# A change to a kernel

A Trainium2 kernel in raw Bass for eight cores. Each change is traced through the code before it is run; then its result is given, and at the end why.

## The inputs

From the reference program:

~~~python
kernel_name = 'mk_seq_preln_d1_jaxref_1024_f6c294'
def setup_inputs(seed: int = 0):
    np.random.seed(seed)
    _w = jnp.asarray
    def _L0_attn_setup():
        import jax, jax.numpy as jnp
        import numpy as np
        B, S, D, G = (2, 2048, 1024, 8)
        key = jax.random.key(seed)
        ks = jax.random.split(key, 7)
        w = 0.02
        return {'hidden_states': jax.random.normal(ks[0], (B, S, D), jnp.float32), 'Wq': jax.random.normal(ks[1], (D, D), jnp.float32) * w, 'bq': jax.random.normal(ks[2], (D,), jnp.float32) * w, 'Wk': jax.random.normal(ks[3], (D, D), jnp.float32) * w, 'bk': jax.random.normal(ks[4], (D,), jnp.float32) * w, 'Wv': jax.random.normal(ks[5], (D, D), jnp.float32) * w, 'bv': jax.random.normal(ks[6], (D,), jnp.float32) * w}
    _L0_attn_in = _L0_attn_setup()
    def _L0_ffn_setup():
        import jax, jax.numpy as jnp
        import numpy as np
        DIM = 1024
        def _reference_tuple_inner(x, W_r, W_k, W_v, mu_r, mu_k):
            B, T, C = x.shape
            x_prev = jnp.concatenate([jnp.zeros((B, 1, C), x.dtype), x[:, :-1, :]], axis=1)
            xr = mu_r * x + (1.0 - mu_r) * x_prev
            xk = mu_k * x + (1.0 - mu_k) * x_prev
            r = jax.nn.sigmoid(jnp.einsum('btc,dc->btd', xr, W_r))
            k = jnp.einsum('btc,dc->btd', xk, W_k)
            k_act = jnp.square(jax.nn.relu(k))
            out = r * jnp.einsum('btc,dc->btd', k_act, W_v)
            new_state = x[:, -1, :]
            return (out, new_state)
        key = jax.random.key(seed)
        ks = jax.random.split(key, 6)
        B, T, C = (8, 2048, DIM)
        x = jax.random.normal(ks[0], (B, T, C), dtype=jnp.float32)
        s = 1.0 / np.sqrt(C)
        W_r = jax.random.uniform(ks[1], (C, C), jnp.float32, -s, s)
        W_k = jax.random.uniform(ks[2], (C, C), jnp.float32, -s, s)
        W_v = jax.random.uniform(ks[3], (C, C), jnp.float32, -s, s)
        mu_r = jax.random.uniform(ks[4], (C,), jnp.float32)
        mu_k = jax.random.uniform(ks[5], (C,), jnp.float32)
        return {'x': x, 'W_r': W_r, 'W_k': W_k, 'W_v': W_v, 'mu_r': mu_r, 'mu_k': mu_k}
    _L0_ffn_in = _L0_ffn_setup()
    _d = {
        "L0_attn_hidden_states": _L0_attn_in["hidden_states"],
        "L0_attn_Wq": _L0_attn_in["Wq"],
        "L0_attn_bq": _L0_attn_in["bq"],
        "L0_attn_Wk": _L0_attn_in["Wk"],
        "L0_attn_bk": _L0_attn_in["bk"],
        "L0_attn_Wv": _L0_attn_in["Wv"],
        "L0_attn_bv": _L0_attn_in["bv"],
        "L0_ffn_W_r": _L0_ffn_in["W_r"],
        "L0_ffn_W_k": _L0_ffn_in["W_k"],
        "L0_ffn_W_v": _L0_ffn_in["W_v"],
        "L0_ffn_mu_r": _L0_ffn_in["mu_r"],
        "L0_ffn_mu_k": _L0_ffn_in["mu_k"],
    }
    _x0 = _d["L0_attn_hidden_states"]
    _d["L0_attn_hidden_states"] = jax.random.normal(jax.random.fold_in(jax.random.key(seed), 1), (4, 4096, 1024), dtype=_x0.dtype)
    del _x0
    return _d
~~~

## The kernel

This version passes the check below. Parts that the changes do not touch are left out, as marked.

~~~python
import numpy as np
import ml_dtypes
import concourse.bass as bass
import concourse.mybir as mybir
from concourse.bass_utils import run_bass_kernel_spmd
F32 = mybir.dt.float32
BF16 = mybir.dt.bfloat16
I32 = mybir.dt.int32
AF = mybir.ActivationFunctionType
OP = mybir.AluOpType
AX = mybir.AxisListType
D = 1024
T = 4096
NH = 8
EPS = 1e-5
W = 228
NSL = 9
NQ = W * NSL
GW = NH * W
NBLK = 4
KPB = 8
SEGS = NBLK * NSL
NIT = SEGS * KPB
NB = NIT // 4
LAG = 10
# ... lines 26 to 62 stand in the diff
    nc = bass.Bass("TRN2", target_bir_lowering=False)
    x_h = nc.dram_tensor("x", [T, D], F32, kind="ExternalInput")
    wq_h = nc.dram_tensor("wq", [256, 4096], F32, kind="ExternalInput")
    wk_h = nc.dram_tensor("wk", [256, 4096], F32, kind="ExternalInput")
# ... lines 67 to 69 left out
    bv_h = nc.dram_tensor("bvrow", [1, D], F32, kind="ExternalInput")
    ident_h = nc.dram_tensor("ident", [128, 128], BF16, kind="ExternalInput")
    identf_h = nc.dram_tensor("identf", [128, 128], F32, kind="ExternalInput")
    out_h = nc.dram_tensor("out", [2048, D], F32, kind="ExternalOutput")
    qd = nc.dram_tensor("qd", [128, NH * NQ], BF16)
    ctxd = nc.dram_tensor("ctxd", [128, NSL * GW], F32)
    wfd = [nc.dram_tensor("wfd%d" % i, [D, D], BF16) for i in range(3)]
    x_rows = x_h.ap()
    def at(name, cols, dt, off):
        return nc.alloc_sbuf_tensor_at(name, [128, cols], dt, offset=off)
    c0 = [BASE]
    def const(name, cols, dt):
        size = cols * (2 if dt == BF16 else 4)
        t = at(name, cols, dt, c0[0])
        c0[0] += (size + 31) // 32 * 32
        assert c0[0] <= KV0
# ... lines 86 to 93 stand in the diff
    veps = const("veps", 4, F32)
    rstd = const("rstd", 4, F32)
    nbias = const("nbias", 4, F32)
    mhalf = const("mhalf", 1, F32)
    epsb = const("epsb", 1, F32)
    fr = const("fr", 32, F32)
    frs = const("frs", 32, F32)
    frp = const("frp", 32, F32)
    expo = const("expo", 32, F32)
    bnd = const("bnd", 32, F32)
    xq4 = const("xq4", 8 * 16, BF16)
    flag = const("flag", 8, I32)
# ... lines 106 to 108 left out
    vN = [at("vN%d" % i, KPB * D, BF16, KV0 + 32768 * i + 16384) for i in range(2)]
    wk = at("wk", 8 * D, BF16, WK0)
    wv = at("wv", 8 * D, BF16, WV0)
    wq = at("wq", 8 * D, BF16, KV0 + 49152)
# ... lines 113 to 125 stand in the diff
    gram = [at("gram%d" % i, D, BF16, A0 + 16384 + 2048 * i) for i in range(2)]
    gsq = [at("gsq%d" % i, D, F32, A0 + 24576 + 4096 * i) for i in range(2)]
# ... lines 128 to 138 stand in the diff
    xn2 = [at("xn2_%d" % i, D, BF16, XN0 + 2048 * i) for i in range(2)]
    xT = [at("xT%d" % i, 2048, BF16, o) for i, o in enumerate((KV0 + 24576, EG0 + 8192))]
    pT = [at("pT%d" % i, 2048, BF16, o) for i, o in enumerate((KV0 + 28672, EG0 + 12288))]
    kact = [at("kact%d" % i, 2048, BF16, EG0 + 16384 + 4096 * i) for i in range(2)]
# ... lines 143 to 147 left out
    ps = nc.alloc_psum_tensor("ps", [128, 4096], F32)
    def bank(i, n=512):
        return ps[:, i * 512:i * 512 + n]
# ... lines 151 to 156 left out
    def psap(off, dims):
        return bass.AP(ps, off, [[4096, 128]] + dims)
    def sem(name):
        return nc.alloc_semaphore("k_" + name)
    d_cst, d_bv, d_mini = sem("d_cst"), sem("d_bv"), sem("d_mini")
    d_xs = [sem("d_xs%d" % i) for i in range(8)]
    d_w = [sem("d_w%d" % i) for i in range(6)]
    d_x = [sem("d_x%d" % i) for i in range(2)]
    d_tr = [sem("d_tr%d" % i) for i in range(2)]
    d_qe = [sem("d_qe%d" % i) for i in range(8)]
# ... lines 167 to 173 stand in the diff
    d_xl = [sem("d_xl%d" % i) for i in range(7)]
    d_out = [sem("d_out%d" % i) for i in range(6)]
# ... lines 176 to 182 stand in the diff
    s_d1, s_d2, s_dn, s_ln, s_rc = sem("d1"), sem("d2"), sem("den"), sem("ln"), sem("recip")
    s_pr, s_ea, s_ed = sem("prob"), sem("evact"), sem("evdve")
    s_ct, s_x1, s_nb, s_nm, s_t2, s_te = (sem("cturn"), sem("x1"), sem("nbias"), sem("norm2"),
                                          sem("turn2"), sem("turn2ev"))
# ... lines 187 to 206 stand in the diff
            stats_at[p], root_at[p + 1], norm_at[p + 2] = [4 * c + 2 * half], [4 * c + 2 * half], [4 * c + 2 * half]
    tiles = ["H"] + list(range(16))
    row0 = {t: (0 if t == "H" else 1 + 128 * t) for t in tiles}
# ... lines 210 to 218 left out
    def fbank_free(e, kind, c, i):
        n = f_at[kind, c, i]
        if n >= 5:
            k2, c2, i2 = fseq[n - 5]
            if k2 == "K":
                e.wait_ge(s_rl, c2 * 8 + i2 + 1)
            elif k2 == "R":
                e.wait_ge(s_sg, c2 * 4 + i2 + 1)
# ... lines 227 to 234 stand in the diff
    def pe_program(e):
        def begin(key):
            u = use[key]
            if u >= 2:
                e.wait_ge(s_dr, u - 1)
            return 2 * (u % 2)
        def turn(t):
# ... lines 242 to 249 left out
            r.then_inc(s_fill, 1)
# ... lines 251 to 254 left out
        def inputs_ready(c):
            if c < 2:
                e.wait_ge(s_dr, use["T", 4 * c + 3] + 1)
            else:
                e.wait_ge(d_tr[c % 2], 64 * (c // 2))
        def unit(kind, c, i, b):
            x = xnT[c % 2]
# ... lines 262 to 274 stand in the diff
                for cj in range(8):
                    r = e.matmul(bank(b), w[:, cj * D + i * 128:cj * D + i * 128 + 128],
                                 x[:, cj * 512:cj * 512 + 512], start=(cj == 0), stop=(cj == 7))
            return r
        def pair(kind, c, p):
            b = begin((kind, c, p))
            inputs_ready(c)
            unit(kind, c, 2 * p, b).then_inc(s_half, 1)
            unit(kind, c, 2 * p + 1, b + 1).then_inc(s_fill, 1)
        def mini_queries():
            b = begin(("QM",))
            e.wait_ge(s_dr, use["T", 8] + 1)
# ... lines 287 to 292 left out
            r.then_inc(s_fill, 1)
# ... lines 294 to 304 left out
        def gram_squares(a):
# ... lines 306 to 312 left out
            r.then_inc(s_fill, 1)
        def sum_squares():
            b = begin(("O",))
            e.wait_ge(s_fr, 4)
            e.matmul(bank(b, 32), ones[:], fr[:], start=True, stop=True).then_inc(s_fill, 1)
        for key in start:
# ... lines 319 to 327 left out
                mini_queries()
            else:
                pair(*key)
# ... lines 331 to 363 stand in the diff
            r.then_inc(s_cx, 1)
        for n in range(NIT):
            m = n - LAG
# ... lines 367 to 374 left out
                ctx(m, 0)
                ctx(m, 1)
            else:
# ... lines 378 to 388 stand in the diff
                e.wait_ge(d_ci[i % 3], 32 * (i // 3 + 1))
# ... lines 390 to 396 stand in the diff
        def turn2(t):
            i = order[t]
# ... lines 399 to 414 left out
        def r_u(c, i):
            b, cp, tt, dh = fbank("R", c, i), c % 2, i // 2, i % 2
# ... lines 417 to 424 left out
        def v_u(c, i):
            b, cp, tt, dh = fbank("V", c, i), c % 2, i // 2, i % 2
# ... lines 427 to 430 left out
            for dj in range(8):
                r = e.matmul(bank(b), kact[cp][:, dj * 256 + tt * 128:dj * 256 + tt * 128 + 128],
                             wvT[:, dj * D + dh * 512:dj * D + dh * 512 + 512], start=(dj == 0), stop=(dj == 7))
            r.then_inc(s_vu, 1)
        for j in range(LAG):
# ... lines 436 to 441 stand in the diff
                ctx_turn(0)
            if j == 7:
# ... lines 444 to 461 left out
    def act_program(e):
        def cast(k):
            w = (wk, wq, wv)[k // 2]
            e.wait_ge(d_w[k], 16)
            e.activation(ap(w, 4 * D + (k % 2) * 512, [[D, 4], [1, 512]]),
                         ap(stage[k], 4 * 512, [[512, 4], [1, 512]]), AF.Copy).then_inc(s_wa, 1)
        def drain_of(key):
            u = use[key]
            e.wait_ge(s_fill, u + 1)
            return 2 * (u % 2)
# ... lines 472 to 481 stand in the diff
                    e.wait_ge(s_qc, i + 1)
                return e.activation(qse[i][:], bank(b), AF.Identity, bias=cvec[:, i:i + 1])
            if c == 3 or i >= 2:
                e.wait_ge(d_qt[i % 2], 16 * (4 * (c - 2) + i // 2))
            return e.activation(qst[i % 2][:], bank(b), AF.Identity, bias=cvec[:, i:i + 1])
        def pair_evict(kind, c, p):
            b = 2 * (use[kind, c, p] % 2)
            e.wait_ge(s_half, pair_no[kind, c, p] + 1)
            r = unit_evict(kind, c, 2 * p, b)
            if kind == "Q":
# ... lines 492 to 498 stand in the diff
        e.wait_ge(d_cst, 48)
        for key in start:
            if key[0] == "T":
                b, t = drain_of(key), key[1]
                if t == 8:
                    e.activation(xq4[:], bank16(b)[:, 0:128], AF.Copy).then_inc(s_dr, 1)
                else:
                    e.activation(ap(xnT[t // 4], (t % 4) * 128, [[512, 8], [1, 128]]), bank16(b)[:, 0:1024],
                                 AF.Copy).then_inc(s_dr, 1)
            elif key[0] == "G":
                b = drain_of(key)
                e.activation(gram[key[1]][:], ps[:, b * 512:b * 512 + 1024], AF.Copy).then_inc(s_dr, 1)
            elif key[0] == "GG":
                b = drain_of(key)
                e.activation(gsq[key[1]][:], ps[:, b * 512:b * 512 + 1024], AF.Square).then_inc(s_dr, 1)
            elif key[0] == "O":
                b = drain_of(key)
                e.activation(frs[:], bank(b, 32), AF.Copy).then_inc(s_dr, 1)
            elif key[0] == "QM":
                b = drain_of(key)
# ... lines 519 to 521 left out
                r.then_inc(s_dr, 1)
            else:
                pair_evict(*key)
            if key in cast_after:
# ... lines 526 to 534 stand in the diff
                    e.wait_ge(s_wd, 6)
# ... lines 536 to 546 stand in the diff
            def recip(b):
                e.wait_ge(s_ln, b + 1)
                if b >= 2:
                    e.wait_ge(s_pr, 2 * (b - 2) + 2)
                e.activation(rr[b % 2][:], den[b % 2][:], AF.Exp, scale=-1.0).then_inc(s_rc, 1)
            def evacuate(s):
                e.wait_ge(s_cx, 2 * (KPB * s + KPB - 1) + 1)
                if 0 < s <= NSL:
# ... lines 555 to 561 stand in the diff
                e.activation(veps[:, 0:2], ap(mv, 2 * (t % 4) + 1, [[2, 2]]), AF.Ln,
                             bias=epsb[:, 0:1]).then_inc(s_lv, 1)
                e.wait_ge(s_lv, k + 1)
                e.activation(rstd[:, t % 4:t % 4 + 2], veps[:, 0:2], AF.Exp, scale=-0.5).then_inc(s_ra, 1)
            for n in range(NIT + 1):
                m, b, j = n - LAG, n // 4, n % 4
                if n >= NIT:
                    if n == NIT:
# ... lines 570 to 588 stand in the diff
        e.wait_ge(s_flag, 1)
        over = e.alloc_register("over_scalar")
        e.reg_load(over, flag[0:1, 0:1])
# ... lines 592 to 595 left out
        def norm2(t):
            i = order[t]
            sl = i % 4
# ... lines 599 to 601 left out
            e.activation(xn2[i % 2][:], x1[xslot[t]][:], AF.Identity,
                         bias=nbias[:, sl:sl + 1], scale=rstd[:, sl:sl + 1]).then_inc(s_nm, 1)
        def turn2_evict(t):
            i = order[t]
            e.wait_ge(s_t2, i + 1)
            if t == "H":
                e.activation(ap(pT[0], 0, [[256, 8]]), cols16(2)[:, :, 0], AF.Identity,
                             scale=cvec[:, 32:33]).then_inc(s_te, 1)
# ... lines 610 to 637 left out
        def sigm(c, i):
            tt, dh = i // 2, i % 2
# ... lines 640 to 666 left out
    def dve_program(e):
        def stats(src, n, rows=128):
            sl = n % 4
# ... lines 670 to 673 left out
        def aggr(n, sl, rows=128):
            s4 = n % 4
            e.bn_aggr(mv[0:rows, sl * 2:sl * 2 + 2], bn12[0:rows, s4 * 12:s4 * 12 + 12]).then_inc(s_mv, 1)
        def norm(dst, src, sl, rows=128):
            e.tensor_scalar(dst[0:rows, :], src[0:rows, :], mv[0:rows, sl * 2:sl * 2 + 1],
                            rstd[0:rows, sl:sl + 1], op0=OP.subtract, op1=OP.mult).then_inc(s_xn, 1)
# ... lines 680 to 690 left out
        def first_norm(t):
            e.wait_ge(s_rs, t + 1)
            if t >= 2:
                e.wait_ge(s_dr, use["T", t - 2] + 1)
            norm(xn[t % 2], xs[t], t % 4)
# ... lines 696 to 702 stand in the diff
        for t in range(4):
            if t + 1 < 4:
# ... lines 705 to 717 left out
        e.wait_ge(s_dr, use["T", 6] + 1)
        norm(xn[0], xt[0], 0, 16)
        cast(1)
        cast(2)
        e.wait_ge(d_cst, 48)
# ... lines 723 to 735 stand in the diff
            else:
                e.wait_ge(s_dr, use["Q", 0, i // 2] + 1)
            e.tensor_copy(ap(qsl, i * W, [[GW, 2], [1, W]]), ap(qse[i], 0, [[W, 2], [1, W]])).then_inc(s_qc, 1)
# ... lines 739 to 744 left out
        for a in range(2):
            e.wait_ge(s_dr, use["GG", a] + 1)
            e.tensor_reduce(fr[:, 8 * a:8 * a + 8], ap(gsq[a], 0, [[128, 8], [1, 128]]), axis=AX.X,
                            op=OP.add).then_inc(s_fr, 1)
        e.wait_ge(s_pw, 1)
        e.scalar_tensor_tensor(bnd[:, 0:16], frp[:, 0:16], 32.0, frp[:, 16:32],
                               op0=OP.mult, op1=OP.add).then_inc(s_fr, 1)
        e.wait_ge(s_fr, 5)
        e.tensor_tensor(bnd[:, 16:24], bnd[:, 0:8], bnd[:, 8:16], op=OP.mult).then_inc(s_fr, 1)
        e.wait_ge(s_fr, 6)
        e.tensor_reduce(bnd[:, 24:25], bnd[:, 16:24], axis=AX.X, op=OP.max).then_inc(s_fr, 1)
        e.wait_ge(s_fr, 7)
        e.tensor_scalar(flag[:, 0:1], bnd[:, 24:25], SCORE_LIMIT, None, op0=OP.is_gt).then_inc(s_flag, 1)
# ... lines 758 to 764 stand in the diff
                                op=OP.max).then_inc(s_gd, 1)
                e.wait_ge(s_gd, 2 * n + 1)
                e.tensor_tensor(both, both, ap(mtree, 0, [[0, 4], [0, 2], [1, W]]),
                                op=OP.subtract).then_inc(s_gd, 1)
# ... lines 769 to 788 stand in the diff
                e.wait_ge(s_rc, b + 1)
                e.tensor_tensor(dst, dst, ap(rr[b % 2], h * 2 * W, [[W, 2], [0, 8], [1, W]]),
                                op=OP.mult).then_inc(s_pr, 1)
            def evacuate(s):
                e.wait_ge(s_cx, 2 * (KPB * s + KPB - 1) + 2)
                if 0 < s <= NSL:
# ... lines 795 to 801 stand in the diff
                    stats(xt[k], t + k + 1)
                    if t >= 12:
# ... lines 804 to 811 left out
            for n in range(NIT + 7):
                b, j = n // 4, n % 4
                if safe and n < NIT:
# ... lines 815 to 823 stand in the diff
                    pair_stats(t)
                for t in norm_at.get(n, []):
# ... lines 826 to 831 stand in the diff
        over = e.alloc_register("over_vector")
        e.reg_load(over, flag[0:1, 0:1])
# ... lines 834 to 837 left out
        def add2(t):
# ... lines 839 to 842 left out
            e.tensor_tensor(xx[:], ps[:, 0:1024], xx[:], op=OP.add).then_inc(s_x1, 1)
# ... lines 844 to 848 left out
        def nbias2(t):
            i = order[t]
            sl = i % 4
# ... lines 852 to 879 left out
        def v_out(c, i):
            tt, dh, t = i // 2, i % 2, 2 * c + i // 2
# ... lines 882 to 884 left out
            if t >= 1:
                e.wait_ge(s_fin, 2 * (t - 1) + dh + 1)
            e.tensor_tensor(ft[dh][:], bank(fbank("V", c, i)), rsb[tt][:, dh * 512:(dh + 1) * 512],
                            op=OP.mult).then_inc(s_ml, 1)
            if dh == 1:
                xx = x1[xslot[t]]
                e.wait_ge(s_ml, n)
                e.tensor_tensor(xx[:, 0:512], xx[:, 0:512], ft[0][:], op=OP.add).then_inc(s_fin, 1)
                e.wait_ge(s_ml, n + 1)
                e.tensor_tensor(xx[:, 512:1024], xx[:, 512:1024], ft[1][:], op=OP.add).then_inc(s_fin, 1)
        add2("H")
        add2(0)
        add2(1)
# ... lines 898 to 904 stand in the diff
        add2(2)
        add2(3)
# ... lines 907 to 919 left out
    def pool_program(e):
        def rstd_of(k, n, sl, rows=128):
            e.wait_ge(s_mv, n + 1)
            e.tensor_scalar(veps[0:rows, sl:sl + 1], mv[0:rows, sl * 2 + 1:sl * 2 + 2], EPS, None,
                            op0=OP.add).then_inc(s_ve, 1)
# ... lines 925 to 951 stand in the diff
            add_ctx(s)
            if s < NSL + 12:
                wi, r4 = (s - NSL) // 4, (s - NSL) % 4
# ... lines 955 to 958 left out
    def sp_program(e):
# ... lines 960 to 965 left out
        def load_x(t):
            if t >= 10:
                e.wait_ge(s_xn, t)
            e.dma_start(xt[t % 2][:], x_rows[t * 128:(t + 1) * 128, :]).then_inc(d_x[t % 2], 16)
        def turn_x(t):
# ... lines 971 to 981 stand in the diff
            src = qse[i] if c < 2 else qst[i % 2]
            e.dma_start(bass.AP(qd, i * NQ + c * 512, [[NH * NQ, 128], [1, 512]]),
                        src[:]).then_inc(d_qe[i] if c < 2 else d_qt[i % 2], 16)
        def load_q(s):
            sl = s % NSL
            if s < NSL:
# ... lines 988 to 991 left out
                else:
                    for k in range(2):
                        e.wait_ge(d_qt[k], 64 * (c - 1))
# ... lines 995 to 1010 stand in the diff
            n0 = min(128, (s0 + 1) * W - r0)
            for r, n, k in ((r0, n0, 0), (r0 + n0, 128 - n0, n0)):
# ... lines 1013 to 1018 left out
            e.dma_start(x1[xslot[t]][:], x_rows[r0:r0 + 128, :]).then_inc(d_xl[i % 7], 16)
        def load_wf(wi, dst):
            e.wait_ge(d_wf[wi], 64)
            e.dma_start(ap(dst, 0, [[D, 8], [1, D]]),
                        wfd[wi].ap().rearrange("(cj p) d -> p cj d", p=128)).then_inc(d_fl[wi], 16)
# ... lines 1024 to 1026 left out
        for dst, src in ((cvec, cvec_h), (ident, ident_h), (identf, identf_h)):
            e.dma_start(dst[:], src.ap()).then_inc(d_cst, 16)
# ... lines 1029 to 1031 left out
        for t in range(4, 8):
            e.dma_start(xs[t][:], x_rows[t * 128:(t + 1) * 128, :]).then_inc(d_xs[t], 16)
        e.dma_start(xt[0][0:16, :], x_rows[2048:2064, :]).then_inc(d_mini, 16)
# ... lines 1035 to 1041 stand in the diff
            for i in range(8):
# ... lines 1043 to 1049 stand in the diff
                turn_x(t)
                turn_x(t + 1)
                if t + 2 < 32:
# ... lines 1053 to 1073 stand in the diff
            load_tile(t)
        e.wait_ge(s_cx, 2 * NIT)
        for t in (4, 5):
# ... lines 1077 to 1102 left out
def _in_maps(inputs):
# ... lines 1104 to 1123 left out
    for c in range(8):
        bi, half = c // 2, c % 2
# ... lines 1126 to 1132 left out
def kernel(**inputs):
# ... lines 1134 to 1137 left out
    for c in range(8):
        bi, half = c // 2, c % 2
        out[bi, half * 2048:(half + 1) * 2048] = np.asarray(res.results[c]["out"])
    return out
~~~

## The check

Each version is built for the chip and then run in the instruction-level simulator with its race detector on. The run must end, and the outputs must be finite and agree with the reference within bounds. A version can fail by a data race, a semaphore race, a deadlock, NaN or inf, wrong values, a read of memory that it has not written, or a refusal by the build. The simulator fills memory that was never written with NaN and refuses most reads of bytes that still belong to an earlier tile.

## Change 1, to the kernel above

~~~diff
--- before.py
+++ after.py
@@ -26,37 +26,37 @@
 RING = 6
 SCORE_LIMIT = 60.0 * 32.0
 BASE = 16512
-CONST_BYTES = 4096
+CONST_BYTES = 2368
 KV0 = BASE + CONST_BYTES
 WK0 = KV0 + 65536
 WV0 = WK0 + 16384
 XNT0 = WV0 + 16384
 XN0 = XNT0 + 16384
 XT0 = XN0 + 4096
-QST0 = XT0 + 8192
-BVZ0 = QST0 + 2048
-A0 = BVZ0 + 2048
+BVB0 = XT0 + 8192
+A0 = BVB0 + 4096
 QSL0 = A0
 RR0 = QSL0 + 7296
 DEN0 = RR0 + 3648
 D10 = DEN0 + 7296
 CXO0 = D10 + 7296
-EG0 = CXO0 + 7296
+C670 = CXO0 + 5472
+EG0 = C670 + 3648
 MT0 = EG0 + 43776
 assert MT0 + 912 <= 229376
 def unit_plan():
     after = {}
-    early = [("V", c, p) for c in (0, 1) for p in range(4)]
-    early += [("Q", c, p) for c in (2, 3) for p in range(4)]
-    early += [("K", c, p) for c in (2, 3) for p in range(4)]
-    early += [("V", c, p) for c in (2, 3) for p in range(4)]
+    early = [("V", c, i) for c in (0, 1) for i in range(8)]
+    early += [("Q", c, i) for c in (2, 3) for i in range(8)]
+    early += [("K", c, i) for c in (2, 3) for i in range(8)]
+    early += [("V", c, i) for c in (2, 3) for i in range(8)]
     for n, u in enumerate(early):
-        after[2 * n + 1] = u
+        after[n] = u
     for blk in (1, 2):
         c0 = 2 * blk + 2
-        late = [(kind, c, p) for kind in "KV" for c in (c0, c0 + 1) for p in range(4)]
+        late = [(kind, c, i) for kind in "KV" for c in (c0, c0 + 1) for i in range(8)]
         for n, u in enumerate(late):
-            after[72 * blk + 4 * n + 1] = u
+            after[72 * blk + 4 * (n // 2) + 1 + n % 2] = u
     return after
 PREP = {2: (2, 8), 3: (14, 19), 4: (56, 60), 5: (66, 78), 6: (123, 129), 7: (139, 147)}
 def build_nc():
@@ -86,8 +86,6 @@
         return t
     ident = const("identsb", 128, BF16)
     identf = const("identfsb", 128, F32)
-    ones = const("onesb", 128, F32)
-    oneb = const("onebf", 128, BF16)
     cvec = const("cvecsb", 40, F32)
     bn12 = const("bn12", 4 * 12, F32)
     mv = const("mv", 4 * 2, F32)
@@ -113,13 +111,14 @@
     xnT = [at("xnT%d" % i, 8 * 512, BF16, XNT0 + 8192 * i) for i in range(2)]
     xn = [at("xn%d" % i, D, BF16, XN0 + 2048 * i) for i in range(2)]
     xt = [at("xt%d" % i, D, F32, XT0 + 4096 * i) for i in range(2)]
-    qst = [at("qst%d" % i, 512, BF16, QST0 + 1024 * i) for i in range(2)]
-    bvz = at("bvz", D, BF16, BVZ0)
+    qst = [at("qst%d" % i, 512, BF16, KV0 + 32768 + 14336 + 1024 * i) for i in range(2)]
+    bvb = at("bvb", D, F32, BVB0)
     qsl = at("qsl", 2 * GW, BF16, QSL0)
     rr = [at("rr%d" % i, 4 * W, BF16, RR0 + 1824 * i) for i in range(2)]
     den = [at("den%d" % i, 4 * W, F32, DEN0 + 3648 * i) for i in range(2)]
     d1 = at("d1", 16 * W, BF16, D10)
-    cxo = at("cxo", GW, F32, CXO0)
+    cxo = at("cxo", 6 * W, F32, CXO0)
+    c67 = [at("c67_%d" % i, 2 * W, F32, C670 + 1824 * i) for i in range(2)]
     eg = [at("eg%d" % i, 2 * GW, BF16, EG0 + 7296 * i) for i in range(RING)]
     mtree = at("mtree", W, F32, MT0)
     xs = [at("xs%d" % i, D, F32, A0 + 4096 * i) for i in range(8)]
@@ -128,11 +127,11 @@
     stage = [at("stage%d" % i, 8 * 512, F32, o) for i, o in enumerate(
         (EG0, EG0 + 16384, KV0 + 32768, KV0 + 16384, EG0, EG0 + 16384))]
     qse = [at("qse%d" % i, 512, BF16, EG0 + 32768 + 1024 * i) for i in range(8)]
-    bvhi = at("bvhi", D, BF16, EG0 + 40960)
+    ones = at("ones", 128, F32, EG0 + 43008)
     wkT = at("wkTs", 8 * D, BF16, WK0)
     wrT = at("wrTs", 8 * D, BF16, WV0)
     wvT = at("wvTs", 8 * D, BF16, KV0)
-    x1o = [KV0 + 16384, KV0 + 20480, XT0, XT0 + 4096, EG0, EG0 + 4096, QST0]
+    x1o = [KV0 + 16384, KV0 + 20480, XT0, XT0 + 4096, EG0, EG0 + 4096, BVB0]
     x1 = [at("x1_%d" % i, D, F32, o) for i, o in enumerate(x1o)]
     cxi = [at("cxi%d" % i, D, F32, XNT0 + 4096 * i) for i in range(3)]
     diff = at("diff", 2048, BF16, XNT0 + 12288)
@@ -167,7 +166,7 @@
     d_qt = [sem("d_qt%d" % i) for i in range(2)]
     d_qm = sem("d_qm")
     d_ql = [sem("d_ql%d" % i) for i in range(2)]
-    d_cx, d_ca = sem("d_cx"), sem("d_ca")
+    d_cx, d_ca, d_c7, d_a7 = sem("d_cx"), sem("d_ca"), sem("d_c7"), sem("d_a7")
     d_wf = [sem("d_wf%d" % i) for i in range(3)]
     d_fl = [sem("d_fl%d" % i) for i in range(3)]
     d_ci = [sem("d_ci%d" % i) for i in range(3)]
@@ -176,7 +175,9 @@
     s_one, s_bn, s_mv, s_ve, s_rs = sem("ones"), sem("bn"), sem("mv"), sem("veps"), sem("rstd")
     s_xn, s_wd, s_wa = sem("xn"), sem("wcastd"), sem("wcasta")
     s_lv, s_ra = sem("lnvar"), sem("rstda")
-    s_bz, s_fr, s_pw, s_flag = sem("bvz"), sem("fr"), sem("pow"), sem("flag")
+    s_fr, s_pw, s_flag = sem("fr"), sem("pow"), sem("flag")
+    s_sf, s_ex, s_uf, s_ua, s_uv = (sem("scores"), sem("exps"), sem("unitfilled"), sem("unitact"), sem("unitdve"))
+    s_67 = sem("sum67")
     s_fill, s_dr, s_half = sem("filled"), sem("drained"), sem("halffilled")
     s_qh, s_qc = sem("queryhalf"), sem("querycopy")
     s_cx, s_gd = sem("ctx"), sem("guard")
@@ -187,20 +188,31 @@
     s_df, s_mk, s_mr = sem("diff"), sem("mixk"), sem("mixr")
     s_ku, s_ru, s_vu = sem("kunit"), sem("runit"), sem("vunit")
     s_rl, s_sq, s_sg, s_ml, s_fin = sem("relu"), sem("square"), sem("sigm"), sem("mul"), sem("fin")
-    start = [("T", t) for t in range(4)] + [("K", 0, 0), ("K", 0, 1)] + [("T", t) for t in range(4, 9)]
-    start += [("K", 1, 0), ("K", 1, 1), ("K", 0, 2), ("K", 0, 3), ("K", 1, 2), ("K", 1, 3), ("G", 0)]
+    start = [("T", t) for t in range(4)] + [("K", 0, 0), ("K", 0, 1)] + [("T", t) for t in range(4, 8)]
+    start += [("K", 1, 0), ("K", 1, 1), ("K", 0, 2), ("T", 8), ("K", 0, 3), ("K", 1, 2), ("K", 1, 3), ("G", 0)]
     start += [("Q", 0, p) for p in range(4)] + [("G", 1), ("QM",), ("Q", 1, 0), ("GG", 0), ("GG", 1)]
     start += [("Q", 1, 1), ("O",), ("Q", 1, 2), ("Q", 1, 3)]
     after = unit_plan()
-    stream = list(start)
-    for n in range(NIT):
-        stream += [("S", n, 0), ("S", n, 1)] + ([after[n]] if n in after else [])
-    use = {key: u for u, key in enumerate(stream)}
-    pair_no = {key: k for k, key in enumerate(key for key in stream if key[0] in "KQV" and len(key) == 3)}
-    last_of_chunk = {}
-    for key in stream:
-        if key[0] in "KQV" and len(key) == 3:
-            last_of_chunk[key[1]] = use[key]
+    use = {key: u for u, key in enumerate(start)}
+    pair_no = {key: k for k, key in enumerate(key for key in start if key[0] in "KQ" and len(key) == 3)}
+    burst_at = {4 * b + 11: b for b in range(NB)}
+    ustream = []
+    for n in range(NIT + LAG):
+        if n in burst_at:
+            ustream.append(("B", burst_at[n]))
+        if n in after:
+            ustream.append(after[n])
+    uidx = {key: u for u, key in enumerate(ustream)}
+    by_act = {key: k for k, key in enumerate(key for key in ustream if key[0] != "V")}
+    by_dve = {key: k for k, key in enumerate(key for key in ustream if key[0] == "V")}
+    def bank4_free(e, key):
+        u = uidx[key]
+        if u:
+            last = ustream[u - 1]
+            if last[0] == "V":
+                e.wait_ge(s_uv, by_dve[last] + 1)
+            else:
+                e.wait_ge(s_ua, by_act[last] + 1)
     norm_at, stats_at, root_at = {}, {}, {}
     for c, pair in PREP.items():
         for half, p in enumerate(pair):
@@ -227,8 +239,10 @@
             else:
                 e.wait_ge(s_ml, c2 * 4 + i2 + 1)
         elif n == 0:
-            e.wait_ge(s_dr, len(stream))
-        elif n <= 2:
+            e.wait_ge(s_ex, 2 * NIT)
+        elif n == 1:
+            e.wait_ge(s_ua, len(by_act))
+        elif n <= 3:
             e.wait_ge(s_ea, SEGS)
         else:
             e.wait_ge(s_ed, SEGS)
@@ -262,13 +276,10 @@
             if kind == "V":
                 tt, dh = i // 2, i % 2
                 cast_done(2, dh)
-                if c == 0 and i == 0:
-                    e.wait_ge(s_bz, 4)
-                e.matmul(bank(b), oneb[:], bvz[:, dh * 512:dh * 512 + 512], start=True, stop=False)
                 for cj in range(8):
                     r = e.matmul(bank(b), x[:, cj * 512 + tt * 128:cj * 512 + tt * 128 + 128],
                                  wv[:, cj * D + dh * 512:cj * D + dh * 512 + 512],
-                                 start=False, stop=(cj == 7))
+                                 start=(cj == 0), stop=(cj == 7))
             else:
                 w = wk if kind == "K" else wq
                 cast_done(0 if kind == "K" else 1, i // 4)
@@ -331,33 +342,56 @@
         def scores(n, hf):
             s, kk = n // KPB, n % KPB
             blk = s // NSL
-            b = begin(("S", n, hf))
+            b = 2 * hf
+            if n:
+                e.wait_ge(s_ex, 2 * n - 1 + hf)
+            else:
+                e.wait_ge(s_dr, len(start) - (hf + len(start) + 1) % 2)
             if hf == 0 and kk == 0:
                 if s < 2:
                     e.wait_ge(s_qc, 8)
                 else:
                     e.wait_ge(d_ql[s % 2], 16 * (s // 2))
                 if s % NSL == 0:
-                    e.wait_ge(s_dr, use["K", 2 * blk + 1, 3] + 1)
+                    if blk == 0:
+                        e.wait_ge(s_dr, use["K", 1, 3] + 1)
+                    else:
+                        e.wait_ge(s_ua, by_act["K", 2 * blk + 1, 7] + 1)
             for g in range(hf * 4, hf * 4 + 4):
                 o = (b + (g % 4) // 2) * 512 + (g % 2) * W
                 r = e.matmul(ps[:, o:o + W], kT[blk % 2][:, g * 1024 + kk * 128:g * 1024 + kk * 128 + 128],
                              qsl[:, (s % 2) * GW + g * W:(s % 2) * GW + (g + 1) * W], start=True, stop=True)
-            r.then_inc(s_fill, 1)
+            r.then_inc(s_sf, 1)
+        def unit_now(kind, c, i):
+            bank4_free(e, (kind, c, i))
+            inputs_ready(c)
+            unit(kind, c, i, 4).then_inc(s_uf, 1)
+        def burst(b):
+            e.wait_ge(s_pr, 2 * b + 2)
+            bank4_free(e, ("B", b))
+            for g in (6, 7):
+                for m in range(4 * b, 4 * b + 4):
+                    kk, half = m % KPB, (m // KPB // NSL) % 2
+                    src = eg[(m // 2) % RING]
+                    o = 2048 + (g - 6) * W
+                    r = e.matmul(ps[:, o:o + W], vN[half][:, kk * D + g * 128:kk * D + g * 128 + 128],
+                                 src[:, (m % 2) * GW + g * W:(m % 2) * GW + (g + 1) * W],
+                                 start=(g == 6 and m % 4 == 0), stop=(g == 7 and m % 4 == 3))
+            r.then_inc(s_uf, 1)
         def ctx(m, hf):
             s, kk = m // KPB, m % KPB
             blk = s // NSL
             src = eg[(m // 2) % RING]
             e.wait_ge(s_pr, m // 2 + 1)
             if s % NSL == 0 and hf == 0:
-                e.wait_ge(s_dr, use["V", 2 * blk + kk // 4, kk % 4] + 1)
+                e.wait_ge(s_uv, by_dve["V", 2 * blk + kk // 4, 2 * (kk % 4) + 1] + 1)
             if kk == 0 and s:
                 if hf == 0:
                     e.wait_ge(s_ea, s)
                 else:
                     e.wait_ge(s_ed, s)
-            for g in range(hf * 4, hf * 4 + 4):
-                o = 2048 + (g // 2) * 512 + (g % 2) * W
+            for g in (range(4), range(4, 6))[hf]:
+                o = 2560 + (g // 2) * 512 + (g % 2) * W
                 r = e.matmul(ps[:, o:o + W], vN[blk % 2][:, kk * D + g * 128:kk * D + g * 128 + 128],
                              src[:, (m % 2) * GW + g * W:(m % 2) * GW + (g + 1) * W],
                              start=(kk == 0 and g % 2 == 0), stop=(kk == KPB - 1 and g % 2 == 1))
@@ -378,11 +412,13 @@
                 scores(n, 0)
                 if m >= 0:
                     ctx(m, 0)
+                if n in burst_at:
+                    burst(burst_at[n])
                 scores(n, 1)
                 if m >= 0:
                     ctx(m, 1)
             if n in after:
-                pair(*after[n])
+                unit_now(*after[n])
         def ctx_turn(t):
             i = order[t]
             for p in range(2):
@@ -390,7 +426,7 @@
             if i:
                 e.wait_ge(s_x1, i)
             else:
-                e.wait_ge(s_dr, len(stream))
+                e.wait_ge(s_ex, 2 * NIT)
             for g in range(8):
                 r = e.transpose(ps[:, g * 128:(g + 1) * 128], cxi[i % 3][:, g * 128:(g + 1) * 128], identf[:])
             r.then_inc(s_ct, 1)
@@ -436,6 +472,10 @@
             m = NIT - LAG + j
             ctx(m, 0)
             ctx(m, 1)
+            if j == 3:
+                burst(NB - 2)
+            if j == 8:
+                burst(NB - 1)
             if j == 1:
                 ctx_turn("H")
             if j == 4:
@@ -472,10 +512,10 @@
         def unit_evict(kind, c, i, b):
             if kind == "K":
                 h, o = (c // 2) % 2, i * 1024 + (c % 2) * 512
+                if (c, i) == (2, 7):
+                    for k in range(2):
+                        e.wait_ge(d_qt[k], 128)
                 return e.activation(kT[h][:, o:o + 512], bank(b), AF.Identity, bias=cvec[:, 8 + i:9 + i])
-            if kind == "V":
-                h, o = (c // 2) % 2, ((c % 2) * 4 + i // 2) * D + (i % 2) * 512
-                return e.activation(vN[h][:, o:o + 512], bank(b), AF.Copy)
             if c < 2:
                 if c == 1:
                     e.wait_ge(d_qe[i], 16)
@@ -492,7 +532,7 @@
                 r.then_inc(s_qh, 1)
             drain_of((kind, c, p))
             unit_evict(kind, c, 2 * p + 1, b + 1).then_inc(s_dr, 1)
-        cast_after = {("T", 3): 0, ("T", 8): 1, ("K", 0, 3): 2, ("K", 1, 3): 3, ("Q", 0, 1): 4, ("Q", 0, 3): 5}
+        cast_after = {("T", 3): 0, ("K", 1, 0): 1, ("K", 0, 3): 2, ("K", 1, 3): 3, ("Q", 0, 1): 4, ("Q", 0, 3): 5}
         e.wait_ge(s_one, 2)
         e.activation(warm[:, 0:1], epsb[:], AF.Exp)
         e.activation(warm[:, 1:2], epsb[:], AF.Ln)
@@ -526,9 +566,8 @@
                 cast(cast_after[key])
         def attention(safe):
             def exps(n, hf):
-                u = use["S", n, hf]
                 o = (n % 2) * GW + hf * 4 * W
-                e.wait_ge(s_fill, u + 1)
+                e.wait_ge(s_sf, 2 * n + hf + 1)
                 if safe:
                     e.wait_ge(s_gd, 2 * n + 2)
                 if n == 0:
@@ -536,11 +575,11 @@
                 elif n == 8:
                     for i in range(8):
                         e.wait_ge(d_qe[i], 32)
-                    e.wait_ge(s_bz, 4)
                 if n >= 2 * RING:
                     e.wait_ge(s_cx, 2 * (n - 2 * RING) + 2)
-                e.activation(eg[(n // 2) % RING][:, o:o + 4 * W], psap((u % 2) * 1024, [[512, 2], [1, 2 * W]]),
-                             AF.Exp, scale=1.0 / 32.0).then_inc(s_dr, 1)
+                    e.wait_ge(s_uf, uidx["B", n // 4 - 3] + 1)
+                e.activation(eg[(n // 2) % RING][:, o:o + 4 * W], psap(hf * 1024, [[512, 2], [1, 2 * W]]),
+                             AF.Exp, scale=1.0 / 32.0).then_inc(s_ex, 1)
             def log_den(b):
                 e.wait_ge(s_dn, b + 1)
                 e.activation(den[b % 2][:], den[b % 2][:], AF.Ln).then_inc(s_ln, 1)
@@ -555,7 +594,21 @@
                     e.wait_ge(d_cx, 16 * s)
                 elif s:
                     e.wait_ge(d_ca, 16 * (s - NSL))
-                e.activation(cxo[:, 0:4 * W], psap(2048, [[512, 2], [1, 2 * W]]), AF.Copy).then_inc(s_ea, 1)
+                e.activation(cxo[:, 0:4 * W], psap(2560, [[512, 2], [1, 2 * W]]), AF.Copy).then_inc(s_ea, 1)
+            def bank4(key):
+                e.wait_ge(s_uf, uidx[key] + 1)
+                if key[0] != "B":
+                    unit_evict(*key, 4).then_inc(s_ua, 1)
+                    return
+                s, second = key[1] // 2, key[1] % 2
+                if second == 0:
+                    if s:
+                        e.wait_ge(s_67, s)
+                elif 0 < s <= NSL:
+                    e.wait_ge(d_c7, 16 * s)
+                elif s:
+                    e.wait_ge(d_a7, 16 * (s - NSL))
+                e.activation(c67[(s + second) % 2][:], bank(4, 2 * W), AF.Copy).then_inc(s_ua, 1)
             def roots(t):
                 k = (t - 8) // 2
                 e.wait_ge(s_mv, t + 3)
@@ -570,19 +623,21 @@
                         evacuate(SEGS - 2)
                         log_den(NB - 1)
                         recip(NB - 1)
+                        bank4(("B", NB - 2))
+                        bank4(("B", NB - 1))
                     continue
                 if m >= 0 and m % KPB == KPB - 1:
                     evacuate(m // KPB)
                 exps(n, 0)
-                if j == 2 and b >= 1 and n - 1 not in after:
+                if j == 2 and b >= 1:
                     recip(b - 1)
+                if n in burst_at:
+                    bank4(("B", burst_at[n]))
                 exps(n, 1)
                 if j == 1 and b >= 1:
                     log_den(b - 1)
-                    if n in after:
-                        recip(b - 1)
-                if n in after:
-                    pair_evict(*after[n])
+                if n in after and after[n][0] != "V":
+                    bank4(after[n])
                 for t in root_at.get(n, []):
                     roots(t)
             evacuate(SEGS - 1)
@@ -696,7 +751,6 @@
         e.memset(mhalf[:], -0.5).then_inc(s_one, 1)
         e.memset(epsb[:], EPS).then_inc(s_one, 1)
         e.memset(ones[:], 1.0).then_inc(s_one, 1)
-        e.memset(oneb[:], 1.0).then_inc(s_one, 1)
         e.memset(expo[:, 0:16], 0.125).then_inc(s_one, 1)
         e.memset(expo[:, 16:32], 0.5).then_inc(s_one, 1)
         first_stats(0)
@@ -723,13 +777,6 @@
         e.tensor_tensor(fr[:, 16:24], cvec[:, 8:16], cvec[:, 8:16], op=OP.mult).then_inc(s_fr, 1)
         e.tensor_tensor(fr[:, 24:32], cvec[:, 0:8], cvec[:, 0:8], op=OP.mult).then_inc(s_fr, 1)
         cast(3)
-        e.wait_ge(d_bv, 16)
-        e.tensor_copy(bvhi[:], xt[1][:]).then_inc(s_bz, 1)
-        e.wait_ge(s_bz, 1)
-        e.tensor_tensor(xt[1][:], xt[1][:], bvhi[:], op=OP.subtract).then_inc(s_bz, 1)
-        e.tensor_scalar(bvz[:], bvhi[:], identf[:, 0:1], None, op0=OP.mult).then_inc(s_bz, 1)
-        e.wait_ge(s_bz, 3)
-        e.scalar_tensor_tensor(bvz[:], xt[1][:], identf[:, 1:2], bvz[:], op0=OP.mult, op1=OP.add).then_inc(s_bz, 1)
         def copy_query(i):
             if i % 2 == 0:
                 e.wait_ge(s_qh, i // 2 + 1)
@@ -758,7 +805,7 @@
         def attention(safe):
             def guard(n):
                 both = psap(0, [[512, 4], [W, 2], [1, W]])
-                e.wait_ge(s_fill, use["S", n, 1] + 1)
+                e.wait_ge(s_sf, 2 * n + 2)
                 if n:
                     e.wait_ge(s_gd, 2 * n)
                 e.tensor_reduce(mtree[:], psap(0, [[1, W], [512, 4], [W, 2]]), axis=AX.XY,
@@ -769,20 +816,30 @@
             def sum1(b, h):
                 q = 2 * b + h
                 src = eg[q % RING]
-                e.wait_ge(s_dr, use["S", 2 * q + 1, 1] + 1)
+                e.wait_ge(s_ex, 4 * q + 4)
                 if b:
                     e.wait_ge(s_dn, b)
                 e.tensor_tensor(d1[:, h * 8 * W:(h + 1) * 8 * W], ap(src, 0, [[GW, 2], [1, 4 * W]]),
                                 ap(src, 4 * W, [[GW, 2], [1, 4 * W]]), op=OP.add).then_inc(s_d1, 1)
-            def sum23(b):
+            def sum2(b):
                 e.wait_ge(s_d1, 2 * b + 2)
                 e.tensor_tensor(ap(d1, 0, [[4 * W, 4], [1, 2 * W]]), ap(d1, 0, [[4 * W, 4], [1, 2 * W]]),
                                 ap(d1, 2 * W, [[4 * W, 4], [1, 2 * W]]), op=OP.add).then_inc(s_d2, 1)
+            def sum3(b):
                 e.wait_ge(s_d2, b + 1)
                 if b >= 2:
                     e.wait_ge(s_rc, b - 1)
                 e.tensor_tensor(den[b % 2][:], ap(d1, 0, [[4 * W, 4], [1, W]]),
                                 ap(d1, W, [[4 * W, 4], [1, W]]), op=OP.add).then_inc(s_dn, 1)
+            def values(n):
+                if n in after and after[n][0] == "V":
+                    kind, c, i = after[n]
+                    h, o, dh = (c // 2) % 2, ((c % 2) * 4 + i // 2) * D + (i % 2) * 512, i % 2
+                    if n == 0:
+                        e.wait_ge(d_bv, 16)
+                    e.wait_ge(s_uf, uidx[after[n]] + 1)
+                    e.tensor_tensor(vN[h][:, o:o + 512], bank(4), bvb[:, dh * 512:dh * 512 + 512],
+                                    op=OP.add).then_inc(s_uv, 1)
             def scale(b, h):
                 q = 2 * b + h
                 dst = ap(eg[q % RING], 0, [[GW, 2], [W, 8], [1, W]])
@@ -795,7 +852,7 @@
                     e.wait_ge(d_cx, 16 * s)
                 elif s:
                     e.wait_ge(d_ca, 16 * (s - NSL))
-                e.tensor_copy(cxo[:, 4 * W:8 * W], psap(3072, [[512, 2], [1, 2 * W]])).then_inc(s_ed, 1)
+                e.tensor_copy(cxo[:, 4 * W:6 * W], bank(7, 2 * W)).then_inc(s_ed, 1)
             def pair_stats(t):
                 for k in range(2):
                     e.wait_ge(d_x[k], 16 * ((t - 8) // 2 + 1))
@@ -815,9 +872,13 @@
                     guard(n)
                 if j == 0 and 1 <= b <= NB:
                     sum1(b - 1, 1)
-                    sum23(b - 1)
+                    values(n - 1)
+                    sum2(b - 1)
+                    sum3(b - 1)
                 if j == 0 and (n + 1 - LAG) % KPB == KPB - 1 and n + 1 >= LAG and n <= NIT:
                     evacuate((n + 1 - LAG) // KPB)
+                if j == 1:
+                    values(n - 1)
                 if j == 0 and b >= 2 and b - 2 < NB:
                     scale(b - 2, 1)
                 for t in stats_at.get(n, []):
@@ -826,6 +887,9 @@
                     pair_norm(t)
                 if j == 2 and b < NB:
                     sum1(b, 0)
+                    values(n - 1)
+                if j == 3:
+                    values(n - 1)
                 if j == 2 and 1 <= b <= NB:
                     scale(b - 1, 0)
         e.wait_ge(s_flag, 1)
@@ -898,7 +962,7 @@
         nbias2("H")
         e.wait_ge(s_cx, 2 * NIT)
         e.wait_ge(d_ca, 16 * (SEGS - 1 - NSL))
-        e.tensor_copy(cxo[:, 4 * W:8 * W], psap(3072, [[512, 2], [1, 2 * W]])).then_inc(s_ed, 1)
+        e.tensor_copy(cxo[:, 4 * W:6 * W], bank(7, 2 * W)).then_inc(s_ed, 1)
         nbias2(0)
         nbias2(1)
         mix(0)
@@ -925,27 +989,40 @@
             e.wait_ge(s_ve, k + 1)
             e.tensor_tensor(rstd[0:rows, sl:sl + 1], veps[0:rows, sl:sl + 1], mhalf[0:rows, 0:1],
                             op=OP.pow).then_inc(s_rs, 1)
-        e.wait_ge(s_one, 6)
+        e.wait_ge(s_one, 5)
         for t in range(8):
             rstd_of(t, t, t % 4)
         rstd_of(8, 8, 0, 16)
+        e.wait_ge(s_dr, use["O",] + 1)
+        e.tensor_tensor(frp[:], frs[:], expo[:], op=OP.pow).then_inc(s_pw, 1)
         e.wait_ge(s_dr, use["QM",] + 1)
         with nc.allow_non_contiguous_dma(reason="eight bytes a head, once"):
             e.dma_start(bass.AP(qd, 2048, [[NH * NQ, 128], [NQ, 8], [1, 4]]),
                         ap(qsm, 0, [[4, 8], [1, 4]])).then_inc(d_qm, 16)
-        e.wait_ge(s_dr, use["O",] + 1)
-        e.tensor_tensor(frp[:], frs[:], expo[:], op=OP.pow).then_inc(s_pw, 1)
+        def add_67(s):
+            e.wait_ge(s_ua, by_act["B", 2 * s + 1] + 1)
+            e.tensor_tensor(c67[s % 2][:], c67[s % 2][:], c67[1 - s % 2][:], op=OP.add).then_inc(s_67, 1)
         def add_ctx(s):
             sl = s % NSL
+            e.wait_ge(s_67, s + 1)
+            if s == NSL:
+                e.wait_ge(d_c7, 16 * NSL)
+            else:
+                e.wait_ge(d_a7, 16 * (s - NSL))
+            e.dma_start(bass.AP(ctxd, sl * GW + 6 * W, [[NSL * GW, 128], [1, 2 * W]]), c67[s % 2][:],
+                        accum_op=OP.add).then_inc(d_a7, 16)
             e.wait_ge(s_ea, s + 1)
             e.wait_ge(s_ed, s + 1)
             if s == NSL:
                 e.wait_ge(d_cx, 16 * NSL)
             else:
                 e.wait_ge(d_ca, 16 * (s - NSL))
-            e.dma_start(bass.AP(ctxd, sl * GW, [[NSL * GW, 128], [1, GW]]), cxo[:],
+            e.dma_start(bass.AP(ctxd, sl * GW, [[NSL * GW, 128], [1, 6 * W]]), cxo[:],
                         accum_op=OP.add).then_inc(d_ca, 16)
+        for s in range(NSL):
+            add_67(s)
         for s in range(NSL, SEGS):
+            add_67(s)
             if s == SEGS - 1:
                 for i in range(3):
                     rstd_of(9 + i, 33 + i, i % 4)
@@ -971,11 +1048,13 @@
             c = t // 4
             e.wait_ge(s_xn, t + 2)
             if t % 4 == 0:
-                e.wait_ge(s_fill, last_of_chunk[c - 2] + 1)
+                e.wait_ge(s_uf, uidx["V", c - 2, 7] + 1)
             e.dma_start_transpose(ap(xnT[c % 2], (t % 4) * 128, [[512, 8], [1, 128]]),
                                   xn[t % 2][:]).then_inc(d_tr[c % 2], 16)
         def store_q(c, i):
-            if i % 2 == 0:
+            if c >= 2:
+                e.wait_ge(s_ua, by_act["Q", c, i] + 1)
+            elif i % 2 == 0:
                 e.wait_ge(s_qh, 4 * c + i // 2 + 1)
             else:
                 e.wait_ge(s_dr, use["Q", c, i // 2] + 1)
@@ -995,16 +1074,21 @@
                 if s == NSL - 1:
                     e.wait_ge(d_qm, 16)
             if s >= 2:
-                e.wait_ge(s_fill, use["S", KPB * (s - 2) + KPB - 1, 1] + 1)
+                e.wait_ge(s_sf, 2 * KPB * (s - 1))
             e.dma_start(qsl[:, (s % 2) * GW:(s % 2) * GW + GW], bass.AP(qd, sl * W, [[NH * NQ, 128], [NQ, 8], [1, W]])
                         ).then_inc(d_ql[s % 2], 16)
+        def store_67(s):
+            e.wait_ge(s_67, s + 1)
+            e.dma_start(bass.AP(ctxd, s * GW + 6 * W, [[NSL * GW, 128], [1, 2 * W]]),
+                        c67[s % 2][:]).then_inc(d_c7, 16)
         def store_ctx(s):
             e.wait_ge(s_ea, s + 1)
             e.wait_ge(s_ed, s + 1)
-            e.dma_start(bass.AP(ctxd, s * GW, [[NSL * GW, 128], [1, GW]]), cxo[:]).then_inc(d_cx, 16)
+            e.dma_start(bass.AP(ctxd, s * GW, [[NSL * GW, 128], [1, 6 * W]]), cxo[:]).then_inc(d_cx, 16)
         def load_tile(t):
             i, r0 = order[t], row0[t]
-            e.wait_ge(d_ca, 16 * (SEGS - 2 * NSL + min(NSL - 1, (r0 + 127) // W) + 1))
+            for d in (d_ca, d_a7):
+                e.wait_ge(d, 16 * (SEGS - 2 * NSL + min(NSL - 1, (r0 + 127) // W) + 1))
             if i >= 3:
                 e.wait_ge(s_ct, i - 2)
             s0 = r0 // W
@@ -1035,7 +1119,7 @@
         load_half(1)
         load_half(2)
         load_half(3)
-        e.dma_start(xt[1][:], bass.AP(bv_h, 0, [[0, 128], [1, D]])).then_inc(d_bv, 16)
+        e.dma_start(bvb[:], bass.AP(bv_h, 0, [[0, 128], [1, D]])).then_inc(d_bv, 16)
         load_half(4)
         load_half(5)
         for c in range(2):
@@ -1043,7 +1127,6 @@
                 store_q(c, i)
         e.wait_ge(s_xn, 9)
         load_x(8)
-        e.wait_ge(s_bz, 4)
         load_x(9)
         for n in range(NIT):
             for t in norm_at.get(n, []):
@@ -1053,21 +1136,23 @@
                     load_x(t + 2)
                     load_x(t + 3)
             if n in after and after[n][0] == "Q":
-                for i in (0, 1):
-                    store_q(after[n][1], 2 * after[n][2] + i)
+                store_q(*after[n][1:])
             s = n // KPB
             if n % KPB == KPB - 1 and s + 2 < SEGS:
                 load_q(s + 2)
             m = n - LAG
+            if n % KPB == 0 and 2 <= n // KPB < NSL + 2:
+                store_67(n // KPB - 2)
             if m >= 0 and m % KPB == KPB - 1 and m // KPB < NSL:
                 store_ctx(m // KPB)
             if n == 224:
                 load_wf(0, wkT)
                 load_wf(1, wrT)
-                e.wait_ge(s_fill, use["S", 215, 1] + 1)
+                e.wait_ge(s_sf, 2 * 216)
                 load_wf(2, wvT)
             if n == 258:
                 e.wait_ge(s_cx, 2 * 216)
+                e.wait_ge(s_uf, uidx["B", 53] + 1)
                 for t in ("H", 0, 1):
                     load_tile(t)
         for t in (2, 3):
~~~

### Trace

1. Diff in order.
- Constants: `CONST_BYTES` 2368, `BVB0`, `C670`, new offsets.
- `unit_plan` schedules single units `(kind, c, i)` instead of pairs.
- `ones` moves under eg[5], `oneb`/`bvz`/`bvhi` go, and `qst` moves into kT[1]. `bvb` is new, `cxo` shrinks to 6W, and `c67` is new.
- Semaphores s_sf, s_ex, s_uf, s_ua, s_uv, s_67, d_c7, d_a7 are added; s_bz goes.
- `start` moves T8; `ustream`, `uidx`, `by_act`, `by_dve`, `burst_at` and `bank4_free` are new. Scores get fixed banks 0-3, units and bursts bank 4, ctx banks 5-7.
- PE: `unit_now`, `burst`; ctx keeps heads 0-5 and heads 6, 7 go to bursts.
- ACT: `bank4`. DVE: `values`, with `sum23` split in two. Pool: `add_67`, split accumulation. SP: `store_67`, new waits.

2. Space. KV0 = 16512+2368 = 18880, WK0 84416, WV0 100800, XNT0 117184, XN0 133568, XT0 137664, BVB0 145856, A0 149952, RR0 157248, DEN0 160896, D10 168192, CXO0 175488, C670 180960, EG0 184608, MT0 228384. MT0+912 = 229296, under 229376, so the assertion holds. Printed constants, rounded to 32, add to 256+512+160+192+32+96+64+640+256+32 = 2240, leaving 128 for lines 106 to 108, which are left out. Nothing printed overflows.

3. Does `ones` at EG0+43008..43520 get overwritten too soon? qse ends at 40960, stage[1] and stage[5] at 32768. eg[5] covers 36480..43776 and is first written by exps(10). ACT drained ("O",) in its start list by waiting on s_fill, so the matmul reading `ones` is complete. Closed by that drain.

4. c67 at 180960..184608 overlaps gsq[1] (178624..182720) and xs[7]. Its first write is `bank4(("B", 0))`, after PE's burst(0), which waits `s_pr, 2`. DVE reaches that increment after reducing gsq, in queue order. Closed.

5. qst in kT[1] starts at byte 14336, element 7168 = 7*1024, which is K unit i = 7. Its first writer for kT[1] is ("K",2,7), guarded by `e.wait_ge(d_qt[k], 128)`. Per parity, chunks 2 and 3 store 4+4 times, and 8*16 = 128. Q(3,7) is at n = 31 and K(2,7) at n = 39. SP issues those stores by n = 31 without needing K(2,7). Closed.

6. Could the first trips block? At n = 0 V(0,0) fills bank 4; DVE runs `values(0)` at its n = 1 after `d_bv, 16` and s_uf. At n = 11, burst(0) wants s_pr ≥ 2. scale(0,0) comes at DVE n = 6 and scale(0,1) at n = 8, behind values(7), whose unit follows scores(7). recip(0) runs at ACT n = 6. PE issues burst(0) after scores(11,0), and ACT takes bank 4 between its two exps. No cycle.

7. ctx banks: offset 2560 is bank 5; heads 0-3 use banks 5, 6 and heads 4, 5 use 3584, bank 7. ACT reads 2560, DVE `bank(7, 2 * W)`. The burst's start flag is set only at its first matmul, so head 7's first write overwrites cleared bits, as the Trainium skill's PSUM page describes for groups in disjoint columns of one bank. That holds.

8. Does every value tile exist before it is consumed? `early` gives V(0,0..7) at n = 0..7 and V(1,0..7) at n = 8..15, since `after[n] = u`. `values` puts V(c,i) at row block `(c % 2) * 4 + i // 2`, columns `(i % 2) * 512`.
ctx(0) at n = 10 waits by_dve of V(0,1); ctx(7) at n = 17 waits V(1,7). These match.
Bursts: `burst_at = {4 * b + 11: b ...}` puts b = 0 at n = 11 and b = 1 at n = 15. Burst 0 reads kk = 0..3, which are V(0,*), finished at n = 7; its bank4_free waits for V(1,2), 11 increments of s_uv. Closed for b = 0.

9. Burst 1 at n = 15 runs `for m in range(4 * b, 4 * b + 4)`, that is m = 4..7, kk = 4..7, half 0. For m = 7, g = 6, it reads `vN[0]` columns 7*1024+768..+895, and for g = 7 the next 128. The writer is V(1,7): row block 4+3 = 7, columns 7680..8191. Those columns are exactly inside it.

10. When is V(1,7) produced? after[15] = ("V",1,7). In PE's loop `burst(burst_at[n])` sits between scores(15,0) and scores(15,1), and `unit_now(*after[n])` comes after both. ustream has the same order: ("B",1), then ("V",1,7). So burst 1 precedes even the matmuls of V(1,7), and DVE's copy can only come later.
Does a wait close it? `e.wait_ge(s_pr, 2 * b + 2)` is 4, about eg only. `bank4_free(e, ("B", 1))` takes the previous entry, V(1,6), so s_uv ≥ 15; V(1,7) would be the 16th. That wait covers V(1,0..6) alone. Lines 367 to 374 are left out, but burst appears only in the printed branch, and `uidx` fixes the order in any case.

11. What lies in those bytes? vN[0] is KV0+16384..32768, exactly stage[3], the fp32 staging of a weight half. Under the name vN, columns 7680..8191 have never been written at burst 1. They still hold staged fp32 weights. The later DVE write waits on s_uf of V(1,7), behind the burst on PE, so the accesses are ordered: it is not a race, but a read of another tile's bytes. If it were let through, arbitrary fp32 low halves read as bf16 would include NaN and infinity patterns.

12. Remaining blocks. Blk 1: burst 19 is at n = 87, V(3,7) at n = 63. Blk 2: its first burst, 36, is at n = 155, V(5,7) at 134. Blk 3: burst 54 is at n = 227, V(7,7) at 206. Only block 0 is short by one unit. vN[0] reuse at n = 105 follows burst 17 at n = 79. SP's turn_x(8) waits for V(0,7) at n = 7 and Q(2) starts at n = 16; no cycle shows.

13. Weighing: no earlier block or refusal appears, and steps 9 to 11 hold on every schedule, because one PE queue fixes the order. The forecast is that burst 1 reads vN[0] bytes still belonging to stage[3] and the simulator refuses it; NaN in the output is the next likeliest form of the same fault.

Verdict before the run: it reads memory that it has not written, or goes out of bounds (chance of passing: 4 in 100).

### Result

The version read memory that it had not written, or went out of bounds.

~~~text
RuntimeError: Attempt to read data for sbuf tensor vN0_64 (id: 27) accessed memory that's potentially conflicting with
  - stage3_109 (line 79, 
~~~

## Trying a fix

Steps 9 to 11 found this fault: vN0 is vN[0], and stage3 is the staging tile whose bytes burst 1 reads before V(1,7) writes them. The message is cut after "line 79,". Burst 1 alone has to follow V(1,7); `burst_at` sets its place on PE, ACT and `ustream` together.

~~~diff
--- before.py
+++ after.py
@@ -196,5 +196,5 @@
     use = {key: u for u, key in enumerate(start)}
     pair_no = {key: k for k, key in enumerate(key for key in start if key[0] in "KQ" and len(key) == 3)}
-    burst_at = {4 * b + 11: b for b in range(NB)}
+    burst_at = {4 * b + 11 + (b == 1): b for b in range(NB)}
     ustream = []
     for n in range(NIT + LAG):
~~~

Burst 1 moves to n = 16, after V(1,7), and `bank4_free` then waits for `s_uv` 16. The new risk is exps(16,0) waiting for burst 1, but PE issues the burst before scores(16,1), and DVE reaches values(15) before evacuate(0), so no cycle appears. ACT takes the bank before Q(2,0), as `ustream` says. The count of bursts and the tail stay as they are. A race or another fault hidden behind the refusal remains possible. Chance of passing: 77 in 100.

The patched version passed the check.

The run confirms that burst 1 after V(1,7) passes (not run on a chip). The patch cures the fault. "Burst 1 alone has to follow V(1,7)" is false: `ctx(7, 0)` waits for it too, and later bursts already follow it. Given up is one position of lead: exps(16,0) now waits for a burst of its own n.

## Why change 1 failed

A wait taken for the PSUM bank orders a burst after units already issued; the values it reads need their producer among them. Before the change heads 6 and 7 were read in `ctx`, behind its own wait for the value pair of the row block it read. The burst took these heads over without that wait. By the code's order a chip would multiply weight bytes as values (not run).

The trace in hindsight. Steps 9 to 11 decided it: the reading burst precedes the producing unit in PE's own order. Recounted, the columns, the 15 against 16 increments and the addresses hold. Step 10's "covers V(1,0..6) alone" is literally false: 15 increments also include V(0,0..7), eight plus seven; the conclusion stands. Steps 1 and 5 place qst inside kT[1], whose declaration is left out. Step 11's NaN patterns are an estimate that no run shows. The first result does not test step 12's later blocks; its counts (87 against 63, 155 against 134, 227 against 206) are right, and the patched version passed with those bursts where they were.

To carry over. When a fused batch of matmuls reads several tiles at once, find the last producer of what the batch reads and check that a wait before the batch covers its write; where the producer starts in the same queue, it must also be issued before the batch; a wait on the previous user of the PSUM bank covers that user and what its counter counted before it, never a unit issued afterwards.
